# A change to a kernel

A Trainium2 kernel in raw Bass. Each change is traced through the code before it is run; then its result is given, and at the end why.

## The inputs

From the reference program:

~~~python
kernel_name = 'mk_adj_resnorm_d2_adj_r2_a75b9e'
~~~

The reference program's inputs, by name, type and shape:

~~~text
x: float32 [2048, 512]
adj: float32 [2048, 2048]
L0_gnn_W: float32 [8, 512, 64]
L0_gnn_a1: float32 [8, 64]
L0_gnn_a2: float32 [8, 64]
L0_gnn_W1: float32 [256, 512]
L0_gnn_b1: float32 [256]
L0_gnn_W2: float32 [128, 256]
L0_gnn_b2: float32 [128]
L0_gnn_W3: float32 [256, 128]
L0_gnn_b3: float32 [256]
L0_gnn_W4: float32 [512, 256]
L0_gnn_b4: float32 [512]
L1_gnn_rel_pair_index: int32 [10000, 2]
L1_gnn_Wq: float32 [512, 512]
L1_gnn_bq: float32 [512]
L1_gnn_Wk: float32 [512, 512]
L1_gnn_bk: float32 [512]
~~~

## The kernel

This version passes the check below. Parts that the changes do not touch are left out, as marked.

~~~python
import concourse.bass as bass
from concourse import mybir
from contextlib import ExitStack
F32 = mybir.dt.float32
BF16 = mybir.dt.bfloat16
I32 = mybir.dt.int32
ALU = mybir.AluOpType
ACT = mybir.ActivationFunctionType
AX = mybir.AxisListType
P = 128
N, F, H, DH = 2048, 512, 8, 64
NT = N // P
KT = F // P
BLK = 512
NB = N // BLK
TI = BLK // P
E1, E2, E3 = 256, 128, 256
EDGES = 10000
ET = 80
EP = EDGES // ET
TRASH = N * N
CH = 8
SPAN = 78.0
LOW = -44.0
EPS = 1e-5
DIAG = 1e-7
NP_BUF = 4
RING = 4
def build(nc, a):
    ds = bass.ds
    with ExitStack() as ctx:
        def sb(name, shape, dt=F32):
            return ctx.enter_context(nc.sbuf_tensor(name, shape, dt))
        def sem(name):
            return ctx.enter_context(nc.semaphore(name))
        def dram(name, shape, dt=F32):
            return nc.dram_tensor(name, shape, dt).ap()
# ... lines 38 to 45 left out
        U = sb("U", [P, NT, H, DH])
        xs = U[:, :, :, :].rearrange("p j h d -> p j (h d)")
        WT = sb("WT", [P, 52, P])
        arena = sb("arena", [P, 15872])
        ED = sb("ED", [P, NT, H])
# ... lines 51 to 55 left out
        e_col = sb("e_col", [P, NT, 2 * H])
        Wa = sb("Wa", [P, KT, 2 * H])
        bcol = sb("bcol", [P, 5])
        zero = sb("zero", [P, 144])
        ident = sb("ident", [P, P])
# ... lines 61 to 82 left out
        x_in = [arena[:, 6144 + 512 * u:6656 + 512 * u] for u in range(2)]
# ... lines 84 to 87 left out
        s_row = arena[0:H, 8704:10752]
        d_row = arena[0:H, 10752:12800]
        d_lim = sb("d_lim", [H, 4])
        d_diag = sb("d_diag", [H, H])
        f_row = arena[0:ET, 12800:12928]
        pair_rows = adjT[:, 0:10, :].rearrange("p a n -> p (a n)").bitcast(F32)
        raw = U[:, :, :, :].rearrange("p j h d -> p (j h d)")
        w_raw = raw[:, 0:6656]
        W1r = w_raw[:, 0:1024].rearrange("p (o n) -> p o n", o=2)
        W2r = w_raw[:, 1024:1280]
        W3r = w_raw[:, 1280:1536].rearrange("p (o n) -> p o n", o=2)
        W4r = w_raw[:, 1536:2560].rearrange("p (o n) -> p o n", o=4)
        Wqr = w_raw[:, 2560:4608].rearrange("p (o n) -> p o n", o=4)
        Wkr = w_raw[:, 4608:6656].rearrange("p (o n) -> p o n", o=4)
        chunks = ([(W1r[:, o, k * P:(k + 1) * P]) for k in range(4) for o in range(2)]
                  + [W2r[:, k * P:(k + 1) * P] for k in range(2)]
                  + [W3r[:, o, :] for o in range(2)]
# ... lines 105 to 107 left out
        W1T = [WT[:, 2 * k:2 * k + 2, :].rearrange("p o n -> p (o n)") for k in range(4)]
        W2T = [WT[:, 8 + k, :] for k in range(2)]
# ... lines 110 to 120 left out
        z1T = arena[:, 8704:12800].rearrange("p (o n) -> p o n", o=2)
        z2T = arena[:, 12800:14848]
# ... lines 123 to 149 left out
        Z = tab[:, 464:592]
# ... lines 151 to 160 left out
        A = [arena[:, 512 * u:512 * u + 512] for u in range(4)]
# ... lines 162 to 164 left out
        ps = ctx.enter_context(nc.psum_tensor("ps", [P, 8, 512], F32))
        psb = ps[:, :, :].rearrange("p b n -> p (b n)").bitcast(BF16).rearrange("p (b n) -> p b n", b=8)
        consts = sem("consts")
        pairs_in = sem("pairs_in")
        w_in = sem("w_in")
        wh_in = sem("wh_in")
        small_in = sem("small_in")
        b4_in_s = sem("b4_in_s")
        bqk_in = sem("bqk_in")
# ... lines 174 to 183 left out
        wt_sb = sem("wt_sb")
        x_in_s = [sem(f"x_in_s{u}") for u in range(2)]
# ... lines 186 to 195 left out
        r_arg = sem("r_arg")
        r_ready = sem("r_ready")
        ed_ready = sem("ed_ready")
        u_ready = sem("u_ready")
# ... lines 200 to 207 left out
        P_ready = sem("P_ready")
# ... lines 209 to 211 left out
        den_ready = sem("den_ready")
        rden_ready = sem("rden_ready")
        att_ev = sem("att_ev")
# ... lines 215 to 219 left out
        z2_ps, z2_sb = sem("z2_ps"), sem("z2_sb")
# ... lines 221 to 272 left out
                   + [(adj_sb, 3), (adj_dg, 1), (att_ev, 1), (z1_sb, 4), (qk_sb, 2), (x1T_sb, 2), (x1_kept, 2), (P_free, NP_BUF), (A_ready, 4), (A_free, 4), (o_ev, 8)]
                   + [(s, 16) for s in qk_dma + out_dma])
        CHUNKS = ET // CH
        block = ctx.enter_context(nc.Block())
        @block.sync
        def _(sp):
            sp.wait_ge(consts, 1)
# ... lines 280 to 282 left out
                             a["W"][:, k * P:(k + 1) * P, :].rearrange("h p d -> p h d")).then_inc(wh_in, 16)
            for u, name in enumerate(("a1", "a2")):
                sp.dma_start(a_in[u], a[name].rearrange("h d -> (h d)").partition_broadcast(P)).then_inc(wh_in, 16)
            sp.dma_start(W1r, a["W1"].rearrange("(o p) n -> p o n", p=P)).then_inc(w_in, 16)
            sp.dma_start(W2r, a["W2"]).then_inc(w_in, 16)
            sp.dma_start(W3r, a["W3"].rearrange("(o p) n -> p o n", p=P)).then_inc(w_in, 16)
            sp.dma_start(W4r, a["W4"].rearrange("(o p) n -> p o n", p=P)).then_inc(w_in, 16)
            sp.dma_start(Wqr, a["Wq"].rearrange("(o p) n -> p o n", p=P)).then_inc(w_in, 16)
            sp.dma_start(Wkr, a["Wk"].rearrange("(o p) n -> p o n", p=P)).then_inc(w_in, 16)
            for u in range(2):
                sp.dma_start(x_in[u], a["x"][u * P:(u + 1) * P, :]).then_inc(x_in_s[u], 16)
            for c, name, n in ((0, "b1", 2), (2, "b2", 1), (3, "b3", 2)):
                for o in range(n):
                    sp.dma_start(bcol[:, c + o:c + o + 1],
                                 a[name][o * P:(o + 1) * P].unsqueeze(1)).then_inc(small_in, 16)
            sp.dma_start(b4_row[:, :], a["b4"].partition_broadcast(P)).then_inc(b4_in_s, 16)
            for w, name in enumerate(("bq", "bk")):
# ... lines 300 to 303 left out
            sp.dma_start(f_dram, f_row).then_inc(f_out, 16)
            sp.wait_ge(f_out, 16)
            sp.dma_start(pair_rows, f_dram.rearrange("t e -> (t e)").partition_broadcast(P)).then_inc(f_in, 16)
            def load_x(i, u):
                sp.wait_ge(xT_ps, i + (u - 1))
                sp.dma_start(x_in[u], a["x"][ds((i + u) * P, P), :]).then_inc(x_in_s[u], 16)
            def load_adj(i, u):
                sp.wait_ge(adj_cast, i + (u - 1))
                sp.dma_start(adj_raw[u], a["adj"][ds((i + u) * P, P), :]).then_inc(adj_in[u], 16)
# ... lines 313 to 319 left out
            with sp.Fori(NT // 4, NT // 2) as i_:
                for u in range(2):
                    load_adj(i_ * 2, u)
            sp.wait_ge(r_ready, 1)
            r_view = r_dram.rearrange("(g b u) n -> g u b n", b=NB, u=2)
            for h in range(H):
                sp.dma_start(r_view[h // 2, h % 2].unsqueeze(0),
                             s_row[h:h + 1, :].rearrange("p (b n) -> p b n", b=NB)).then_inc(r_out, 16)
            sp.wait_ge(r_out, 16 * H)
            for u in range(2):
                sp.dma_start(r_b[u], r_dram[u, :].partition_broadcast(P)).then_inc(r_in[u], 16)
            for k in range(4):
                sp.dma_start(d_dram[(60 + k) * P * BLK:(61 + k) * P * BLK, :].rearrange("(p m n) o -> p m (n o)", m=4, n=P),
                             zero[:, 0:P].unsqueeze(1).broadcast_to([P, 4, P])).then_inc(zeroed, 16)
            with sp.Fori(0, (NB * H - 2) // 2) as g_:
                g = g_ * 2
                for u in range(2):
                    sp.wait_ge(P_ready, (g + (u + 1)) * NT)
                    sp.dma_start(r_b[u], r_dram[ds(g + (u + 2), 1), :].rearrange("o n -> (o n)").partition_broadcast(P)
                                 ).then_inc(r_in[u], 16)
                for k in range(4):
                    sp.dma_start(d_dram[ds((g * 2 + k) * (P * BLK), P * BLK), :].rearrange("(p m n) o -> p m (n o)", m=4, n=P),
                                 zero[:, 0:P].unsqueeze(1).broadcast_to([P, 4, P])).then_inc(zeroed, 16)
            sp.wait_ge(us_ready, 2 * H)
            sp.dma_start(xs, a["x"].rearrange("(t p) n -> p t n", p=P)).then_inc(x_res_in, 16)
# ... lines 345 to 364 left out
        def _(pool):
            nc.gpsimd.memset(pairs[:, :], 0).then_inc(consts, 1)
            nc.gpsimd.memset(zero[:, :], 0.0).then_inc(consts, 1)
            nc.gpsimd.memset(ones[:, :], 1.0).then_inc(consts, 1)
            nc.gpsimd.memset(cst[:, 0:1], EPS).then_inc(consts, 1)
            nc.gpsimd.memset(cst[:, 1:2], LOW).then_inc(consts, 1)
            nc.gpsimd.memset(cst[:, 2:3], DIAG).then_inc(consts, 1)
            nc.gpsimd.memset(ident[:, :], 0.0).then_inc(consts, 1)
            nc.gpsimd.memset(tri, 1.0).then_inc(consts, 1)
            pool.wait_ge(consts, 8)
            nc.gpsimd.affine_select(ident[:, :], ident[:, :], [[-1, P]], ALU.not_equal, 1.0,
                                    base=0, channel_multiplier=1).then_inc(consts, 1)
            nc.gpsimd.affine_select(tri, tri, [[-1, P]], ALU.is_gt, 0.0,
                                    base=0, channel_multiplier=1).then_inc(consts, 1)
            nc.gpsimd.iota(biota[:, :], [[1, P]], 0, 0, allow_small_or_imprecise_dtypes=True).then_inc(consts, 1)
            nc.gpsimd.iota(eid[:, :], [[1, ET]], 0, ET).then_inc(consts, 1)
            pool.wait_ge(consts, 12)
            nc.gpsimd.tensor_copy(identb[:, :], ident[:, :]).then_inc(consts, 1)
            for s, n in credits:
                pool.sem_inc(s, n)
            pool.wait_ge(idx_ready, 1)
            pool.wait_ge(consts, 13)
            for t in range(ET):
                if t:
                    pool.wait_ge(t_out, 16 * t)
                nc.gpsimd.indirect_dma_start(
                    out=t_dram, out_offset=bass.IndirectOffsetOnAxis(ap=tidx[:, t:t + 1], axis=0),
                    in_=eid[:, t:t + 1], in_offset=None).then_inc(t_out, 16)
            pool.wait_ge(t_out, 16 * ET)
            adj_flat = a["adj"].rearrange("i (j o) -> (i j) o", o=1)
            for t in range(ET):
                nc.gpsimd.indirect_dma_start(
                    out=t_got[:, t:t + 1], out_offset=None, in_=t_dram,
                    in_offset=bass.IndirectOffsetOnAxis(ap=tidx[:, t:t + 1], axis=0)).then_inc(t_in, 16)
                nc.gpsimd.indirect_dma_start(
                    out=adj_got[:, t:t + 1], out_offset=None, in_=adj_flat,
                    in_offset=bass.IndirectOffsetOnAxis(ap=fn_i[:, t:t + 1], axis=0)).then_inc(aj_in, 16)
            for w in range(2):
                pool.wait_ge(qk_dma[w], 16 * (NT + 1))
            pool.wait_ge(x1_kept, NT + 2)
            pool.wait_ge(sq_done, 2 * NT)
            for t in range(ET):
                if t >= RING:
                    pool.wait_ge(rows_used, t - RING + 1)
                nc.gpsimd.indirect_dma_start(
                    out=k_rows[t % RING], out_offset=None, in_=k_dram,
                    in_offset=bass.IndirectOffsetOnAxis(ap=obj_i[:, t:t + 1], axis=0)).then_inc(k_in[t % RING], 16)
                nc.gpsimd.indirect_dma_start(
                    out=q_rows[t % RING], out_offset=None, in_=q_dram,
                    in_offset=bass.IndirectOffsetOnAxis(ap=sub_i[:, t:t + 1], axis=0)).then_inc(q_in[t % RING], 16)
            pool.wait_ge(didx_ready, 1)
            pool.wait_ge(zeroed, 16 * 64)
            for t in range(ET):
                if t % CH == 0:
                    pool.wait_ge(v_ready, 2 + t // CH + 1)
                nc.gpsimd.indirect_dma_start(
                    out=d_dram, out_offset=bass.IndirectOffsetOnAxis(ap=didx[:, t:t + 1], axis=0),
                    in_=v_e[:, t:t + 1], in_offset=None).then_inc(d_out, 16)
        @block.tensor
        def _(pe):
            mm, tr = nc.tensor.matmul, nc.tensor.transpose
            pe.wait_ge(consts, 13)
            pe.wait_ge(fn_ready, 1)
            tr(ps[0:ET, 7, 0:P], fn_f, ident[:, :]).then_inc(fn_ps, 1)
            pe.wait_ge(w_in, 16 * 6)
            for g in range(13):
                pe.wait_ge(wt_sb, g + 1)
                for k in range(4):
                    last = tr(ps[:, g % 2, k * P:(k + 1) * P], chunks[4 * g + k], ident[:, :])
# ... lines 434 to 437 left out
            def x_transposed(i):
                for u in range(2):
                    pe.wait_ge(x_in_s[u], i * 8 + 16)
                    pe.wait_ge(xT_sb, i + (u + 1))
                    for k in range(KT):
                        last = tr(ps[:, 2 + u, k * P:(k + 1) * P], x_in[u][:, k * P:(k + 1) * P], ident[:, :])
                    last.then_inc(xT_ps, 1)
            def x_products(i):
                for u in range(2):
                    pe.wait_ge(xT_sb, i + (u + 3))
                    pe.wait_ge(wh_sb, i + (u + 1))
                    pe.wait_ge(e_sb, i + (u + 1))
                    for k in range(KT):
                        mm(ps[:, 4 + u, :], xT[u][:, k * P:(k + 1) * P], W_in[:, k, :], start=(k == 0), stop=(k == KT - 1))
                    for k in range(KT):
                        last = mm(ps[:, 6 + u, 0:2 * H], xT[u][:, k * P:(k + 1) * P], Wa[:, k, :],
                                  start=(k == 0), stop=(k == KT - 1))
                    last.then_inc(wh_ps, 1)
            def adj_transposed(i, u):
                pe.wait_ge(adj_cast, i + (u + 1))
                for half in range(2):
                    pe.wait_ge(adj_sb, (i + u) * 2 + (half + 2))
                    for k in range(8):
                        j = half * 8 + k
                        last = tr(psb[:, half, k * P:(k + 1) * P], adj_b[u][:, j * P:(j + 1) * P], identb[:, :])
                    last.then_inc(adj_ps, 1)
            with pe.Fori(0, NT // 4) as i_:
                x_transposed(i_ * 2)
                x_products(i_ * 2)
            pe.wait_ge(wt_sb, 2 + 13)
            with pe.Fori(0, NT // 4) as i_:
                x_transposed(i_ * 2 + NT // 2)
                adj_transposed(i_ * 2, 0)
# ... lines 471 to 481 left out
                last.then_inc(rows_ps, 1)
            pe.wait_ge(d_ready, 1)
            mm(ps[:, 6, 0:H], ones[:, :], d_diag[:, :], start=True, stop=True).then_inc(d_ps, 1)
            with pe.Fori(NT // 4, NT // 2) as i_:
                for u in range(2):
                    adj_transposed(i_ * 2, u)
            pe.wait_ge(rows_sb, 8)
            for k in range(8):
                last = mm(ps[:, 2 + k // 4, (k % 4) * P:(k % 4 + 1) * P], ones[:, :], ones[:, :], start=True, stop=True)
            last.then_inc(bank_set, 1)
            with pe.Fori(0, H // 2) as hp:
                with pe.Fori(0, NB // 2) as b2:
                    for v in range(2):
                        m = hp * NB + b2 * 2 + v
                        pe.wait_ge(att_ev, m * 2 + 1)
                        for u in range(2):
                            pe.wait_ge(us_ready, hp * 4 + (2 * u + 2))
                            for j in range(NT):
                                pe.wait_ge(P_ready, m * (2 * NT) + (u * NT + j + 1))
                                mm(ps[:, 2 * v + u, :], Us[u][:, j, :], Pw[j % NP_BUF], start=(j == 0),
                                   stop=(j == NT - 1)).then_inc(P_free, 1)
            pe.wait_ge(wt_sb, 2 + 13)
            with pe.Fori(0, NB // 2) as b2:
                for v in range(2):
                    b = b2 * 2 + v
                    pe.wait_ge(enc_ready, b * 4 + 6)
                    for o in range(2):
                        pe.wait_ge(z1_sb, b * 2 + (o + 1))
                        for k in range(KT):
                            last = mm(ps[:, 2 + 2 * v + o, :], W1T[k][:, o * P:(o + 1) * P],
                                      encT[:, k, ds(b * BLK, BLK)], start=(k == 0), stop=(k == KT - 1))
                        last.then_inc(z1_ps, 1)
            for b in range(NB):
                pe.wait_ge(z1_sb, 4 + 2 * b + 2)
                for k in range(2):
                    last = mm(ps[:, 6 + b % 2, :], W2T[k], z1T[:, k, b * BLK:(b + 1) * BLK], start=(k == 0), stop=(k == 1))
                last.then_inc(z2_ps, 1)
                if b >= 1:
                    pe.wait_ge(z2_sb, b)
            pe.wait_ge(z1_sb, 4 + 2 * NB)
            for b in range(NB):
                pe.wait_ge(z2_sb, b + 1)
                if b == 0:
                    pe.wait_ge(z2_sb, NB)
                if b >= 2:
                    pe.wait_ge(z3_sb, 2 * (b - 1))
# ... lines 528 to 540 left out
            def x1_transposed(t, u):
                pe.wait_ge(x1_ready, t + 1)
                pe.wait_ge(x1T_sb, t + 1)
                for k in range(KT):
                    last = tr(ps[:, 2 + u, k * P:(k + 1) * P], y[u][:, k * P:(k + 1) * P], ident[:, :])
                last.then_inc(x1T_ps, 1)
            def q_and_k(t, u, more=True):
                pe.wait_ge(x1T_sb, t + 3)
                for w, wT in enumerate((WqT, WkT)):
                    pe.wait_ge(qk_sb, t * 2 + (w + 1))
                    for k in range(KT):
                        last = mm(ps[:, 4 + w, :], x1T[u][:, k * P:(k + 1) * P], wT[k],
                                  start=(k == 0), stop=(k == KT - 1))
                    last.then_inc(qk_ps, 1)
                    if w == 0 and more:
                        x1_transposed(t + 1, 1 - u)
# ... lines 557 to 598 left out
            pe.wait_ge(c_ready, 1)
            tr(ps[0:NT, 0, 0:P], c_col, ident[:, :]).then_inc(c_ps, 1)
            pe.wait_ge(t9_ready, 1)
            pe.wait_ge(mg_sb, 2 + CHUNKS)
# ... lines 603 to 626 left out
        def _(act):
            fn = nc.scalar.activation
            act.wait_ge(fn_ps, 1)
            nc.scalar.copy(f_row, ps[0:ET, 7, 0:P]).then_inc(f_row_ready, 1)
            for g in range(13):
                act.wait_ge(wt_ps, g + 1)
                nc.scalar.copy(WT[:, 4 * g:4 * g + 4, :].rearrange("p t n -> p (t n)"), ps[:, g % 2, :]).then_inc(wt_sb, 1)
            def x_copies(i):
                for u in range(2):
                    act.wait_ge(xT_ps, i + (u + 1))
                    act.wait_ge(wh_ps, i + (u + 1))
                    nc.scalar.copy(xT[u], ps[:, 2 + u, :]).then_inc(xT_sb, 1)
            def wh_copies(i):
                for u in range(2):
                    act.wait_ge(wh_ps, i + (u + 3))
                    nc.scalar.copy(U[:, ds(i + u, 1), :, :].rearrange("p o h d -> p (o h d)"),
                                   ps[:, 4 + u, :]).then_inc(wh_sb, 1)
                    nc.scalar.copy(e_col[:, ds(i + u, 1), :], ps[:, 6 + u, 0:2 * H]).then_inc(e_sb, 1)
            def adj_cast_and_sum(i, u):
                act.wait_ge(adj_in[u], i * 8 + 16)
                act.wait_ge(adj_sb, (i + u) * 2 + 1)
                fn(adj_b[u], adj_raw[u], ACT.Copy, accum_out=adj_sum[:, ds(i + u, 1)]).then_inc(adj_cast, 1)
            with act.Fori(0, NT // 4) as i_:
                x_copies(i_ * 2)
# ... lines 651 to 656 left out
            for g in range(4):
                act.wait_ge(rows_ps, g + 1)
                nc.scalar.copy(s_row[:, g * BLK:(g + 1) * BLK], ps[0:H, 2 + 2 * (g % 2), :]).then_inc(rows_sb, 1)
                nc.scalar.copy(d_row[:, g * BLK:(g + 1) * BLK], ps[0:H, 3 + 2 * (g % 2), :]).then_inc(rows_sb, 1)
            with act.Fori(NT // 4, 3 * NT // 8) as i_:
                for u in range(2):
                    adj_cast_and_sum(i_ * 2, u)
            act.wait_ge(r_arg, 1)
            fn(s_row, s_row, ACT.Exp, scale=0.8).then_inc(r_ready, 1)
            act.wait_ge(shift_ready, 1)
            fn(q_col[:, :, :], e_col[:, :, H:2 * H], ACT.Exp, scale=-0.8).then_inc(ed_ready, 1)
            fn(ED[:, :, :], e_col[:, :, H:2 * H], ACT.Exp).then_inc(ed_ready, 1)
            with act.Fori(3 * NT // 8, NT // 2) as i_:
                for u in range(2):
                    adj_cast_and_sum(i_ * 2, u)
            act.wait_ge(u_ready, NT)
            act.wait_ge(r_out, 16 * H)
            def sources(hp, u):
                h = hp * 2 + u
                nc.scalar.copy(Us[u][:, :, u * DH:u * DH + DH], U[:, :, ds(h, 1), :].rearrange("p j o d -> p (j o) d")).then_inc(us_ready, 1)
                nc.scalar.copy(Us[u][:, :, (1 - u) * DH:(2 - u) * DH], ED[:, :, ds(h, 1)].broadcast_to([P, NT, DH])).then_inc(us_ready, 1)
            def denominators(m, v):
                act.wait_ge(P_free, m * (2 * NT) + NP_BUF)
                act.wait_ge(att_ev, m * 2 + 1)
                nc.scalar.copy(den[0:DH, :], ps[DH:P, 2 * (1 - v), :]).then_inc(den_ready, 1)
                nc.scalar.copy(den[DH:P, :], ps[0:DH, 2 * (1 - v) + 1, :]).then_inc(den_ready, 1)
            def pair_denominators(hp):
                with act.Fori(0, NB // 2) as b2:
                    for v in range(2):
                        denominators(hp * NB + b2 * 2 + v, v)
# ... lines 687 to 692 left out
                    act.wait_ge(P_free, hp * (NB * 2 * NT) + ((NB * 2 - 1 + u) * NT + NP_BUF))
                    sources(hp + 1, u)
            pair_denominators(H // 2 - 1)
            denominators(H // 2 * NB, 0)
            act.wait_ge(small_in, 16 * 5)
            with act.Fori(0, NB) as b:
                for k in range(KT):
                    act.wait_ge(min_ready, b * 4 + (k + 1))
                    fn(ebuf[:, k % 2, :], ebuf[:, k % 2, :], ACT.Exp).then_inc(exp_ready, 1)
            with act.Fori(0, NB // 2) as b2:
                for v in range(2):
                    b = b2 * 2 + v
                    for o in range(2):
                        act.wait_ge(z1_ps, b * 2 + (o + 1))
                        fn(z1T[:, o, ds(b * BLK, BLK)], ps[:, 2 + 2 * v + o, :], ACT.Relu,
                           bias=bcol[:, o:o + 1]).then_inc(z1_sb, 1)
            for b in range(NB):
                act.wait_ge(z2_ps, b + 1)
                fn(z2T[:, b * BLK:(b + 1) * BLK], ps[:, 6 + b % 2, :], ACT.Relu, bias=bcol[:, 2:3]).then_inc(z2_sb, 1)
            for b in range(NB):
                for o in range(2):
                    act.wait_ge(z3_ps, b * 2 + o + 1)
                    fn(z3T[:, o, b * BLK:(b + 1) * BLK], ps[:, 2 + 2 * (b % 2) + o, :], ACT.Relu,
                       bias=bcol[:, 3 + o:4 + o]).then_inc(z3_sb, 1)
            act.wait_ge(var_ready, NT)
            fn(rstd[:, :], var[:, :, 1], ACT.Ln, bias=cst[:, 0:1]).then_inc(ln_ready, 1)
            act.wait_ge(ln_ready, 1)
            fn(rstd[:, :], rstd[:, :], ACT.Exp, scale=-0.5).then_inc(rstd_ready, 1)
            with act.Fori(0, NT // 2) as t2:
                for u in range(2):
                    t = t2 * 2 + u
                    act.wait_ge(x1T_ps, t + 1)
                    nc.scalar.copy(x1T[u], ps[:, 2 + u, :]).then_inc(x1T_sb, 1)
                    nc.scalar.copy(xs[:, ds(t, 1), :], y[u]).then_inc(x1_kept, 1)
            act.wait_ge(sq_ready, 1)
            fn(glob[0:1, 2:3], glob[0:1, 2:3], ACT.Ln).then_inc(g1_ready, 1)
            act.wait_ge(g_all, 1)
            fn(glob[:, 5:6], ps[:, 3, 0:1], ACT.Exp, scale=0.5).then_inc(bound_ready, 1)
            act.wait_ge(beta_ready, 1)
            with act.Fori(0, CHUNKS) as c:
                act.wait_ge(e1_arg, c + 1)
                fn(e1[:, ds(c * (CH * H), CH * H)], e1[:, ds(c * (CH * H), CH * H)], ACT.Exp, scale=glob[:, 3:4],
                   bias=cst[:, 1:2]).then_inc(e1_ready, 1)
                act.wait_ge(oh_used, c + 3)
                nc.scalar.copy(ObT[:, ds(c * CH, CH), :].rearrange("p t e -> p (t e)"),
                               ps[:, 2:4, :].rearrange("p b n -> p (b n)")).then_inc(obT_sb, 1)
            act.wait_ge(lse_arg, 1)
            fn(base, base, ACT.Ln).then_inc(lse_ready, 1)
            act.wait_ge(m_ready, 1)
            fn(dterm, Z, ACT.Exp, scale=-1.0, bias=cst[:, 2:3]).then_inc(tabs_ready, 1)
            fn(base, Z, ACT.Exp, scale=-1.0).then_inc(tabs_ready, 1)
            act.wait_ge(p_arg, 1)
            fn(m_e, m_e, ACT.Exp).then_inc(p_exp, 1)
            act.wait_ge(c_ps, 1)
            nc.scalar.copy(c_row, ps[0:NT, 0, 0:P]).then_inc(c_row_ready, 1)
# ... lines 748 to 756 left out
        def _(dve):
            v = nc.vector
            own = [0]
            def own_step(ins):
                own[0] += 1
                ins.then_inc(dve_own, 1)
                dve.wait_ge(dve_own, own[0])
# ... lines 764 to 782 left out
            for k in range(KT):
                for w in range(2):
                    own_step(v.tensor_tensor(wa_tmp, W_in[:, k, :], a_in[w], ALU.mult))
                    v.tensor_reduce(Wa[:, k, w * H:(w + 1) * H], wa_tmp.rearrange("p (h d) -> p h d", h=H),
                                    AX.X, ALU.add).then_inc(wa_ready, 1)
                    dve.wait_ge(wa_ready, 2 * k + w + 1)
            dve.wait_ge(f_in, 16)
# ... lines 790 to 799 left out
            def adj_copies(i, u):
                dve.wait_ge(adj_cast, i + (u + 1))
                dve.wait_ge(adj_dg, i + (u + 1))
                v.scalar_tensor_tensor(out=junk0, in0=adj_b[u].rearrange("p (j n) -> p j n", n=P)[:, ds(i + u, 1), :]
                                       .rearrange("p o n -> p (o n)"), scalar=1.0, in1=identb[:, :], op0=ALU.mult,
                                       op1=ALU.mult, accum_out=adj_diag[:, ds(i + u, 1)]).then_inc(adj_dg, 1)
                for half in range(2):
                    dve.wait_ge(adj_ps, (i + u) * 2 + (half + 1))
                    v.tensor_copy(adjT[:, half * 8:half * 8 + 8, ds((i + u) * P, P)],
                                  psb[:, half, :].rearrange("p (j n) -> p j n", n=P)).then_inc(adj_sb, 1)
# ... lines 810 to 814 left out
            own_step(v.tensor_reduce(d_lim[:, 1:2], d_row, AX.X, ALU.min))
            own_step(v.tensor_tensor(d_lim[:, 2:3], d_lim[:, 0:1], d_lim[:, 1:2], ALU.subtract))
            v.tensor_scalar(d_diag[:, :], ident[0:H, 0:H], d_lim[:, 0:1], None, ALU.mult).then_inc(d_ready, 1)
            own_step(v.tensor_scalar(s_row, s_row, d_lim[:, 0:1], 0.0, ALU.add, ALU.max))
            v.tensor_scalar(s_row, s_row, d_lim[:, 2:3], None, ALU.min).then_inc(r_arg, 1)
            dve.wait_ge(d_ps, 1)
            v.tensor_tensor(e_col[:, :, H:2 * H], e_col[:, :, H:2 * H],
                            ps[:, 6, 0:H].unsqueeze(1).broadcast_to([P, NT, H]), ALU.subtract).then_inc(shift_ready, 1)
            with dve.Fori(NT // 4, NT // 2) as i_:
                for u in range(2):
                    adj_copies(i_ * 2, u)
            dve.wait_ge(ed_ready, 2)
            for j in range(NT):
                v.tensor_tensor(U[:, j, :, :], U[:, j, :, :],
                                ED[:, j, :].unsqueeze(2).broadcast_to([P, H, DH]), ALU.mult).then_inc(u_ready, 1)
            dve.wait_ge(bqk_in, 32)
            dve.wait_ge(bank_set, 1)
            def divide(m, w, step):
                if step == 0:
                    dve.wait_ge(den_ready, m * 2 + 2)
                if step < 4:
                    part = slice(step * P, (step + 1) * P)
                    v.reciprocal(den[:, part], den[:, part]).then_inc(rden_ready, 1)
                else:
                    u = step - 4
                    rows = slice(u * DH, (u + 1) * DH)
                    dve.wait_ge(rden_ready, m * 4 + 4)
                    v.tensor_tensor(enc_all[rows, ds(m * BLK, BLK)], ps[rows, 2 * (1 - w) + u, :], den[rows, :],
                                     ALU.mult).then_inc(att_ev, 1)
            at_slot = {8: 0, 10: 1, 12: 2, 14: 3, 17: 4, 19: 5}
            with dve.Fori(0, H // 2) as hp:
                with dve.Fori(0, NB // 2) as b2:
                    for w in range(2):
                        b = b2 * 2 + w
                        m = hp * NB + b
                        for u in range(2):
                            dve.wait_ge(r_in[u], m * 16 + 16)
                            for j in range(NT):
# ... lines 853 to 855 left out
                                v.scalar_tensor_tensor(out=Pw[j % NP_BUF], in0=r_b[u],
                                                        scalar=q_col[:, j, ds(hp * 2 + u, 1)],
                                                        in1=adjT[:, j, ds(b * BLK, BLK)], op0=ALU.max,
                                                        op1=ALU.mult).then_inc(P_ready, 1)
            for step in range(6):
                divide(H // 2 * NB, 0, step)
            dve.wait_ge(att_ev, NB * H + 3)
            with dve.Fori(0, NB) as b:
                for k in range(KT):
                    dve.wait_ge(enc_ready, b * 4 + (k + 1))
                    v.tensor_scalar(ebuf[:, k % 2, :], encT[:, k, ds(b * BLK, BLK)], 0.0, None, ALU.min).then_inc(min_ready, 1)
                    if k % 2:
                        for s in (k - 1, k):
                            dve.wait_ge(exp_ready, b * 4 + (s + 1))
                            v.scalar_tensor_tensor(out=encT[:, s, ds(b * BLK, BLK)], in0=ebuf[:, s % 2, :], scalar=-1.0,
                                                   in1=encT[:, s, ds(b * BLK, BLK)], op0=ALU.add,
                                                   op1=ALU.max).then_inc(enc_ready, 1)
            dve.wait_ge(b4_in_s, 16)
            dve.wait_ge(x_res_in, 16)
            v.tensor_tensor(xs, xs, b4_row[:, :].unsqueeze(1).broadcast_to([P, NT, F]), ALU.add).then_inc(b4_added, 1)
            dve.wait_ge(b4_added, 1)
            for t in range(NT):
                dve.wait_ge(z4_ps, t + 1)
                v.tensor_tensor(xs[:, t, :], ps[:, 6 + t % 2, :], xs[:, t, :], ALU.add).then_inc(y_ready, 1)
                dve.wait_ge(y_ready, t + 1)
                v.bn_stats(stats[:, t, :], xs[:, t, :]).then_inc(st_ready, 1)
# ... lines 882 to 885 left out
            def normalised(t, u):
                dve.wait_ge(x1_kept, t + 1)
                v.tensor_scalar(y[u], xs[:, ds(t, 1), :].rearrange("p o n -> p (o n)"),
                                var[:, ds(t, 1), 0:1].rearrange("p o n -> p (o n)"),
                                rstd[:, ds(t, 1)], ALU.subtract, ALU.mult).then_inc(x1_ready, 1)
            def q_and_k_biased(t):
                for w in range(2):
                    dve.wait_ge(qk_ps, t * 2 + (w + 1))
                    dve.wait_ge(qk_dma[w], t * 16 + 16)
                    v.tensor_tensor(qk_out[w], ps[:, 4 + w, :], bqk[:, w, :], ALU.add).then_inc(qk_sb, 1)
                    dve.wait_ge(qk_sb, t * 2 + (w + 3))
                    v.tensor_tensor(prod[w], qk_out[w], qk_out[w], ALU.mult).then_inc(sq_done, 1)
                    dve.wait_ge(sq_done, t * 2 + (w + 1))
                    v.tensor_reduce(norms[:, w, ds(t * H, H)], prod[w].rearrange("p (h d) -> p h d", h=H), AX.X,
                                    ALU.add).then_inc(norm_done, 1)
            for u in range(2):
                normalised(u, u)
# ... lines 903 to 939 left out
            def one_hot(c, u, vals, nh):
                one_hot_b(c, u)
                weighted(c, u, vals, nh).then_inc(oh_ready, 1)
            def one_hot_b(c, u):
                v.tensor_tensor(Ob[u], biota[:, :].unsqueeze(1).broadcast_to([P, CH, P]),
                                b_f[:, ds(c * CH, CH)].unsqueeze(2).broadcast_to([P, CH, P]),
                                ALU.is_equal).then_inc(oh_ready, 1)
            def weighted(c, u, vals, nh):
                return v.tensor_tensor(Wc[u][:, 0:CH * NT * nh].rearrange("p (t k h) -> p t k h", t=CH, k=NT),
                                       vals[:, ds(c * CH, CH), :].unsqueeze(2).broadcast_to([P, CH, NT, nh]),
                                       Oa[:, ds(c * CH, CH), :].unsqueeze(3).broadcast_to([P, CH, NT, nh]), ALU.mult)
# ... lines 951 to 1049 left out
            def aggregator(b, jq):
                for u in range(4):
                    n = b * NT + jq * 4 + u
                    dve.wait_ge(A_free, n + 1)
                    v.tensor_tensor(A[u], adjT[:, ds(jq * 4 + u, 1), ds(b * BLK, BLK)].rearrange("p o n -> p (o n)"),
                                    c_b[:, ds(b * BLK, BLK)], ALU.mult).then_inc(A_tmp, 1)
                    dve.wait_ge(A_tmp, n + 1)
                    dve.wait_ge(d_slot[u], b * 64 + jq * 16 + 16)
                    v.tensor_tensor(A[u], A[u], d_in[u], ALU.add).then_inc(A_ready, 1)
# ... lines 1059 to 1084 left out
_INS = {"x": "x", "adj": "adj", "W": "L0_gnn_W", "a1": "L0_gnn_a1", "a2": "L0_gnn_a2",
# ... lines 1086 to 1088 left out
def kernel(**inputs):
# ... lines 1090 to 1095 left out
    for short, name in _INS.items():
        arr = _np.ascontiguousarray(inputs[name])
        arrays[f"in_{short}"] = arr
        args[short] = nc.dram_tensor(f"in_{short}", arr.shape, _mybir.dt.from_np(arr.dtype), kind="ExternalInput").ap()
    args["out"] = nc.dram_tensor("out_0", (N, F), F32, kind="ExternalOutput").ap()
# ... lines 1101 to 1104 left out
~~~

## The check

Each version is built for the chip and then run in the instruction-level simulator with its race detector on. The run must end, and the outputs must be finite and agree with the reference within bounds. A version can fail by a data race, a semaphore race, a deadlock, NaN or inf, wrong values, a read of memory that it has not written, or a refusal by the build. The simulator fills memory that was never written with NaN and refuses most reads of bytes that still belong to an earlier tile.

## Change 1, to the kernel above

~~~diff
--- before.py
+++ after.py
@@ -92,13 +92,13 @@
         f_row = arena[0:ET, 12800:12928]
         pair_rows = adjT[:, 0:10, :].rearrange("p a n -> p (a n)").bitcast(F32)
         raw = U[:, :, :, :].rearrange("p j h d -> p (j h d)")
-        w_raw = raw[:, 0:6656]
+        w_raw = raw[:, 0:2560]
         W1r = w_raw[:, 0:1024].rearrange("p (o n) -> p o n", o=2)
         W2r = w_raw[:, 1024:1280]
         W3r = w_raw[:, 1280:1536].rearrange("p (o n) -> p o n", o=2)
         W4r = w_raw[:, 1536:2560].rearrange("p (o n) -> p o n", o=4)
-        Wqr = w_raw[:, 2560:4608].rearrange("p (o n) -> p o n", o=4)
-        Wkr = w_raw[:, 4608:6656].rearrange("p (o n) -> p o n", o=4)
+        Wqr = arena[:, 12928:14976].rearrange("p (o n) -> p o n", o=4)
+        Wkr = WT[:, 36:52, :].rearrange("p t n -> p (t n)").rearrange("p (o n) -> p o n", o=4)
         chunks = ([(W1r[:, o, k * P:(k + 1) * P]) for k in range(4) for o in range(2)]
                   + [W2r[:, k * P:(k + 1) * P] for k in range(2)]
                   + [W3r[:, o, :] for o in range(2)]
@@ -167,6 +167,9 @@
         consts = sem("consts")
         pairs_in = sem("pairs_in")
         w_in = sem("w_in")
+        wqk_in = sem("wqk_in")
+        wqk_ps = sem("wqk_ps")
+        wqk_sb = sem("wqk_sb")
         wh_in = sem("wh_in")
         small_in = sem("small_in")
         b4_in_s = sem("b4_in_s")
@@ -273,6 +276,7 @@
                    + [(adj_sb, 3), (adj_dg, 1), (att_ev, 1), (z1_sb, 4), (qk_sb, 2), (x1T_sb, 2), (x1_kept, 2), (P_free, NP_BUF), (A_ready, 4), (A_free, 4), (o_ev, 8)]
                    + [(s, 16) for s in qk_dma + out_dma])
         CHUNKS = ET // CH
+        WB = 5
         block = ctx.enter_context(nc.Block())
         @block.sync
         def _(sp):
@@ -283,14 +287,12 @@
                              a["W"][:, k * P:(k + 1) * P, :].rearrange("h p d -> p h d")).then_inc(wh_in, 16)
             for u, name in enumerate(("a1", "a2")):
                 sp.dma_start(a_in[u], a[name].rearrange("h d -> (h d)").partition_broadcast(P)).then_inc(wh_in, 16)
+            for u in range(2):
+                sp.dma_start(x_in[u], a["x"][u * P:(u + 1) * P, :]).then_inc(x_in_s[u], 16)
             sp.dma_start(W1r, a["W1"].rearrange("(o p) n -> p o n", p=P)).then_inc(w_in, 16)
             sp.dma_start(W2r, a["W2"]).then_inc(w_in, 16)
             sp.dma_start(W3r, a["W3"].rearrange("(o p) n -> p o n", p=P)).then_inc(w_in, 16)
             sp.dma_start(W4r, a["W4"].rearrange("(o p) n -> p o n", p=P)).then_inc(w_in, 16)
-            sp.dma_start(Wqr, a["Wq"].rearrange("(o p) n -> p o n", p=P)).then_inc(w_in, 16)
-            sp.dma_start(Wkr, a["Wk"].rearrange("(o p) n -> p o n", p=P)).then_inc(w_in, 16)
-            for u in range(2):
-                sp.dma_start(x_in[u], a["x"][u * P:(u + 1) * P, :]).then_inc(x_in_s[u], 16)
             for c, name, n in ((0, "b1", 2), (2, "b2", 1), (3, "b3", 2)):
                 for o in range(n):
                     sp.dma_start(bcol[:, c + o:c + o + 1],
@@ -304,6 +306,8 @@
             sp.dma_start(f_dram, f_row).then_inc(f_out, 16)
             sp.wait_ge(f_out, 16)
             sp.dma_start(pair_rows, f_dram.rearrange("t e -> (t e)").partition_broadcast(P)).then_inc(f_in, 16)
+            sp.dma_start(Wqr, a["Wq"].rearrange("(o p) n -> p o n", p=P)).then_inc(wqk_in, 16)
+            sp.dma_start(Wkr, a["Wk"].rearrange("(o p) n -> p o n", p=P)).then_inc(wqk_in, 16)
             def load_x(i, u):
                 sp.wait_ge(xT_ps, i + (u - 1))
                 sp.dma_start(x_in[u], a["x"][ds((i + u) * P, P), :]).then_inc(x_in_s[u], 16)
@@ -426,8 +430,8 @@
             pe.wait_ge(consts, 13)
             pe.wait_ge(fn_ready, 1)
             tr(ps[0:ET, 7, 0:P], fn_f, ident[:, :]).then_inc(fn_ps, 1)
-            pe.wait_ge(w_in, 16 * 6)
-            for g in range(13):
+            pe.wait_ge(w_in, 16 * 4)
+            for g in range(WB):
                 pe.wait_ge(wt_sb, g + 1)
                 for k in range(4):
                     last = tr(ps[:, g % 2, k * P:(k + 1) * P], chunks[4 * g + k], ident[:, :])
@@ -464,7 +468,7 @@
             with pe.Fori(0, NT // 4) as i_:
                 x_transposed(i_ * 2)
                 x_products(i_ * 2)
-            pe.wait_ge(wt_sb, 2 + 13)
+            pe.wait_ge(wt_sb, 2 + WB)
             with pe.Fori(0, NT // 4) as i_:
                 x_transposed(i_ * 2 + NT // 2)
                 adj_transposed(i_ * 2, 0)
@@ -482,10 +486,16 @@
                 last.then_inc(rows_ps, 1)
             pe.wait_ge(d_ready, 1)
             mm(ps[:, 6, 0:H], ones[:, :], d_diag[:, :], start=True, stop=True).then_inc(d_ps, 1)
-            with pe.Fori(NT // 4, NT // 2) as i_:
-                for u in range(2):
-                    adj_transposed(i_ * 2, u)
             pe.wait_ge(rows_sb, 8)
+            pe.wait_ge(wqk_in, 32)
+            for first in (4 * WB + 16, 4 * WB):
+                for k in range(16):
+                    last = tr(ps[:, 2 + k // 4, (k % 4) * P:(k % 4 + 1) * P], chunks[first + k], ident[:, :])
+                last.then_inc(wqk_ps, 1)
+                with pe.Fori(*((NT // 4, 3 * NT // 8) if first > 4 * WB else (3 * NT // 8, NT // 2))) as i_:
+                    for u in range(2):
+                        adj_transposed(i_ * 2, u)
+                pe.wait_ge(wqk_sb, 4 if first > 4 * WB else 8)
             for k in range(8):
                 last = mm(ps[:, 2 + k // 4, (k % 4) * P:(k % 4 + 1) * P], ones[:, :], ones[:, :], start=True, stop=True)
             last.then_inc(bank_set, 1)
@@ -500,7 +510,6 @@
                                 pe.wait_ge(P_ready, m * (2 * NT) + (u * NT + j + 1))
                                 mm(ps[:, 2 * v + u, :], Us[u][:, j, :], Pw[j % NP_BUF], start=(j == 0),
                                    stop=(j == NT - 1)).then_inc(P_free, 1)
-            pe.wait_ge(wt_sb, 2 + 13)
             with pe.Fori(0, NB // 2) as b2:
                 for v in range(2):
                     b = b2 * 2 + v
@@ -508,13 +517,13 @@
                     for o in range(2):
                         pe.wait_ge(z1_sb, b * 2 + (o + 1))
                         for k in range(KT):
-                            last = mm(ps[:, 2 + 2 * v + o, :], W1T[k][:, o * P:(o + 1) * P],
+                            last = mm(ps[:, 4 + 2 * v + o, :], W1T[k][:, o * P:(o + 1) * P],
                                       encT[:, k, ds(b * BLK, BLK)], start=(k == 0), stop=(k == KT - 1))
                         last.then_inc(z1_ps, 1)
             for b in range(NB):
                 pe.wait_ge(z1_sb, 4 + 2 * b + 2)
                 for k in range(2):
-                    last = mm(ps[:, 6 + b % 2, :], W2T[k], z1T[:, k, b * BLK:(b + 1) * BLK], start=(k == 0), stop=(k == 1))
+                    last = mm(ps[:, b % 2, :], W2T[k], z1T[:, k, b * BLK:(b + 1) * BLK], start=(k == 0), stop=(k == 1))
                 last.then_inc(z2_ps, 1)
                 if b >= 1:
                     pe.wait_ge(z2_sb, b)
@@ -628,7 +637,7 @@
             fn = nc.scalar.activation
             act.wait_ge(fn_ps, 1)
             nc.scalar.copy(f_row, ps[0:ET, 7, 0:P]).then_inc(f_row_ready, 1)
-            for g in range(13):
+            for g in range(WB):
                 act.wait_ge(wt_ps, g + 1)
                 nc.scalar.copy(WT[:, 4 * g:4 * g + 4, :].rearrange("p t n -> p (t n)"), ps[:, g % 2, :]).then_inc(wt_sb, 1)
             def x_copies(i):
@@ -658,17 +667,20 @@
                 act.wait_ge(rows_ps, g + 1)
                 nc.scalar.copy(s_row[:, g * BLK:(g + 1) * BLK], ps[0:H, 2 + 2 * (g % 2), :]).then_inc(rows_sb, 1)
                 nc.scalar.copy(d_row[:, g * BLK:(g + 1) * BLK], ps[0:H, 3 + 2 * (g % 2), :]).then_inc(rows_sb, 1)
-            with act.Fori(NT // 4, 3 * NT // 8) as i_:
-                for u in range(2):
-                    adj_cast_and_sum(i_ * 2, u)
-            act.wait_ge(r_arg, 1)
-            fn(s_row, s_row, ACT.Exp, scale=0.8).then_inc(r_ready, 1)
             act.wait_ge(shift_ready, 1)
+            fn(ED[:, :, :], e_col[:, :, H:2 * H], ACT.Exp).then_inc(ed_ready, 1)
             fn(q_col[:, :, :], e_col[:, :, H:2 * H], ACT.Exp, scale=-0.8).then_inc(ed_ready, 1)
-            fn(ED[:, :, :], e_col[:, :, H:2 * H], ACT.Exp).then_inc(ed_ready, 1)
-            with act.Fori(3 * NT // 8, NT // 2) as i_:
-                for u in range(2):
-                    adj_cast_and_sum(i_ * 2, u)
+            for step, tile in enumerate((36, 20)):
+                act.wait_ge(wqk_ps, step + 1)
+                for g in range(4):
+                    nc.scalar.copy(WT[:, tile + 4 * g:tile + 4 * g + 4, :].rearrange("p t n -> p (t n)"),
+                                   ps[:, 2 + g, :]).then_inc(wqk_sb, 1)
+                if step == 1:
+                    act.wait_ge(r_arg, 1)
+                    fn(s_row, s_row, ACT.Exp, scale=0.8).then_inc(r_ready, 1)
+                with act.Fori((2 + step) * NT // 8, (3 + step) * NT // 8) as i_:
+                    for u in range(2):
+                        adj_cast_and_sum(i_ * 2, u)
             act.wait_ge(u_ready, NT)
             act.wait_ge(r_out, 16 * H)
             def sources(hp, u):
@@ -693,22 +705,25 @@
                     act.wait_ge(P_free, hp * (NB * 2 * NT) + ((NB * 2 - 1 + u) * NT + NP_BUF))
                     sources(hp + 1, u)
             pair_denominators(H // 2 - 1)
-            denominators(H // 2 * NB, 0)
-            act.wait_ge(small_in, 16 * 5)
-            with act.Fori(0, NB) as b:
+            def elu_exp(b):
                 for k in range(KT):
                     act.wait_ge(min_ready, b * 4 + (k + 1))
                     fn(ebuf[:, k % 2, :], ebuf[:, k % 2, :], ACT.Exp).then_inc(exp_ready, 1)
+            elu_exp(0)
+            denominators(H // 2 * NB, 0)
+            with act.Fori(1, NB) as b:
+                elu_exp(b)
+            act.wait_ge(small_in, 16 * 5)
             with act.Fori(0, NB // 2) as b2:
                 for v in range(2):
                     b = b2 * 2 + v
                     for o in range(2):
                         act.wait_ge(z1_ps, b * 2 + (o + 1))
-                        fn(z1T[:, o, ds(b * BLK, BLK)], ps[:, 2 + 2 * v + o, :], ACT.Relu,
+                        fn(z1T[:, o, ds(b * BLK, BLK)], ps[:, 4 + 2 * v + o, :], ACT.Relu,
                            bias=bcol[:, o:o + 1]).then_inc(z1_sb, 1)
             for b in range(NB):
                 act.wait_ge(z2_ps, b + 1)
-                fn(z2T[:, b * BLK:(b + 1) * BLK], ps[:, 6 + b % 2, :], ACT.Relu, bias=bcol[:, 2:3]).then_inc(z2_sb, 1)
+                fn(z2T[:, b * BLK:(b + 1) * BLK], ps[:, b % 2, :], ACT.Relu, bias=bcol[:, 2:3]).then_inc(z2_sb, 1)
             for b in range(NB):
                 for o in range(2):
                     act.wait_ge(z3_ps, b * 2 + o + 1)
@@ -815,18 +830,21 @@
             own_step(v.tensor_reduce(d_lim[:, 1:2], d_row, AX.X, ALU.min))
             own_step(v.tensor_tensor(d_lim[:, 2:3], d_lim[:, 0:1], d_lim[:, 1:2], ALU.subtract))
             v.tensor_scalar(d_diag[:, :], ident[0:H, 0:H], d_lim[:, 0:1], None, ALU.mult).then_inc(d_ready, 1)
-            own_step(v.tensor_scalar(s_row, s_row, d_lim[:, 0:1], 0.0, ALU.add, ALU.max))
-            v.tensor_scalar(s_row, s_row, d_lim[:, 2:3], None, ALU.min).then_inc(r_arg, 1)
             dve.wait_ge(d_ps, 1)
             v.tensor_tensor(e_col[:, :, H:2 * H], e_col[:, :, H:2 * H],
                             ps[:, 6, 0:H].unsqueeze(1).broadcast_to([P, NT, H]), ALU.subtract).then_inc(shift_ready, 1)
+            own_step(v.tensor_scalar(s_row, s_row, d_lim[:, 0:1], 0.0, ALU.add, ALU.max))
+            v.tensor_scalar(s_row, s_row, d_lim[:, 2:3], None, ALU.min).then_inc(r_arg, 1)
+            dve.wait_ge(ed_ready, 2)
             with dve.Fori(NT // 4, NT // 2) as i_:
                 for u in range(2):
                     adj_copies(i_ * 2, u)
-            dve.wait_ge(ed_ready, 2)
-            for j in range(NT):
-                v.tensor_tensor(U[:, j, :, :], U[:, j, :, :],
-                                ED[:, j, :].unsqueeze(2).broadcast_to([P, H, DH]), ALU.mult).then_inc(u_ready, 1)
+                    for k in range(2):
+                        j = i_ * 4 + (2 * u + k - NT)
+                        v.tensor_tensor(U[:, ds(j, 1), :, :].rearrange("p o h d -> p (o h) d"),
+                                        U[:, ds(j, 1), :, :].rearrange("p o h d -> p (o h) d"),
+                                        ED[:, ds(j, 1), :].rearrange("p o h -> p (o h)").unsqueeze(2).broadcast_to([P, H, DH]),
+                                        ALU.mult).then_inc(u_ready, 1)
             dve.wait_ge(bqk_in, 32)
             dve.wait_ge(bank_set, 1)
             def divide(m, w, step):
@@ -857,10 +875,7 @@
                                                         scalar=q_col[:, j, ds(hp * 2 + u, 1)],
                                                         in1=adjT[:, j, ds(b * BLK, BLK)], op0=ALU.max,
                                                         op1=ALU.mult).then_inc(P_ready, 1)
-            for step in range(6):
-                divide(H // 2 * NB, 0, step)
-            dve.wait_ge(att_ev, NB * H + 3)
-            with dve.Fori(0, NB) as b:
+            def elu(b):
                 for k in range(KT):
                     dve.wait_ge(enc_ready, b * 4 + (k + 1))
                     v.tensor_scalar(ebuf[:, k % 2, :], encT[:, k, ds(b * BLK, BLK)], 0.0, None, ALU.min).then_inc(min_ready, 1)
@@ -870,6 +885,14 @@
                             v.scalar_tensor_tensor(out=encT[:, s, ds(b * BLK, BLK)], in0=ebuf[:, s % 2, :], scalar=-1.0,
                                                    in1=encT[:, s, ds(b * BLK, BLK)], op0=ALU.add,
                                                    op1=ALU.max).then_inc(enc_ready, 1)
+            dve.wait_ge(att_ev, 2 * (H // 2 * NB) + 1)
+            dve.wait_ge(P_ready, NB * H * NT)
+            with dve.Fori(0, NB - 1) as b:
+                elu(b)
+            for step in range(6):
+                divide(H // 2 * NB, 0, step)
+            dve.wait_ge(att_ev, NB * H + 3)
+            elu(NB - 1)
             dve.wait_ge(b4_in_s, 16)
             dve.wait_ge(x_res_in, 16)
             v.tensor_tensor(xs, xs, b4_row[:, :].unsqueeze(1).broadcast_to([P, NT, F]), ALU.add).then_inc(b4_added, 1)
~~~

### Trace

**Step 1. The hunks in order.**
- `w_raw` shrinks to 2560 columns of `U`. `Wqr` moves to `arena[:, 12928:14976]`, and `Wkr` to `WT[:, 36:52, :]`.
- New semaphores `wqk_in`, `wqk_ps`, `wqk_sb`, and `WB = 5`.
- SP: `x_in` loads move earlier. The Wq/Wk loads move after the `pair_rows` load and count on `wqk_in`.
- PE: 5 weight groups instead of 13. Wk and Wq are transposed into banks 2..5 around two halves of the adjacency loop. z1 goes to banks 4..7 and z2 to banks 0, 1.
- ACT: mirrored weight copies. `ED`/`q_col` exps come before the casts, and the `s_row` exp after the second weight copy. `elu_exp(0)` comes before the last `denominators`.
- DVE: the shift precedes the `s_row` clamp, the `U` products join the adjacency loop, and `elu` for blocks 0..2 precedes the last `divide`.

**Step 2. Chunk counts and places.** The chunk list holds 8 + 2 + 2 chunks, then W4, Wq, Wk, for the 52 tiles of `WT`. Hence W4 has 8 and `4 * WB` = 20 is the first Wq chunk; 36 is the first Wk chunk. `Wkr` is 16·128 = 2048 columns, viewed as 4 × 512. `Wqr` ends at 14976, below 15872. Both shapes fit.

**Step 3. Does the in-place Wk transpose destroy its source?** PE issues 16 transposes from `Wkr`, and only the last increments `wqk_ps`. Matmuls complete in program order, as the Trainium skill's TensorE page states. ACT waits `wqk_ps` ≥ 1, then overwrites `WT[:, 36:52]`, so every read is finished. For Wq the destination is tiles 20..35 and the source is arena, so nothing overlaps. Both loads share `wqk_in`, but PE waits for the full 32, so no partial count is trusted.

**Step 4. Banks 2..5 around the weight transposes.** The last readers are the eight ACT row copies; `pe.wait_ge(rows_sb, 8)` now stands before the transposes. Wq reuses the banks after `wqk_sb` ≥ 4, the four Wk copies. The ones-matmuls on banks 2, 3 come after `wqk_sb` ≥ 8. `adj_transposed` uses banks 0, 1 only, and the DVE read of bank 6 is elsewhere.

**Step 5. Can the four engines lock?** PE gives `d_ps` once DVE gives `d_ready`; DVE then gives `shift_ready`. ACT runs the two exps, giving `ed_ready` = 2, so DVE enters its loop. PE transposes Wk without needing ACT beyond `rows_sb`; ACT copies and casts i = 8..11 (`Fori(4, 6)`), matching PE's `Fori(4, 6)`. PE then needs `wqk_sb` ≥ 4, already given, and transposes Wq. ACT copies, takes `r_arg` (set by DVE before its loop) and casts 12..15. PE's second range is 6..8. SP's `load_adj` finishes on `adj_cast` before it waits for `r_ready`, which ACT gives before casting 12. Every wait has an earlier giver.

**Step 6. The `U` products.** j = i_·4 + 2u + k − 16. For i_ = 4 this gives 0..3, for i_ = 5 gives 4..7, and for i_ = 7 gives 12..15. Sixteen `u_ready` increments result, as ACT's `u_ready` ≥ NT asks. `ED` is complete by the `ed_ready` wait that now precedes the loop; ACT wrote `U` before it in its in-order queue. The operand shapes are [P, 8, 64] on all three sides.

**Step 7. Is `Wqr` alive when its arena bytes are reused?** f_row ends at column 12928, z2T starts at 12800 much later, and d_row ends at 12800. SP's `r_b` load waits for `r_ready`, which ACT now gives after `wqk_ps` ≥ 2, so a reuse by `r_b` would be ordered. Lines 84–87 and 123–164 are partly left out, so an early tenant such as `W_in` cannot be excluded or asserted. WT tiles 36..51 had no earlier use in the printed code.

**Step 8. The early `elu`.** `att_ev` starts at 1 and each of 16 in-loop divides adds 2, so 33 is reached at the end of m = 15; the new wait asks 2·16 + 1 = 33. Divide m stores the preceding block. Block b = 2 of the last head pair is attention block 14, stored by divide 15, so elu 0..2 has its inputs. The last divide stores block 15, which is b = 3, and `elu(3)` stands after `att_ev` ≥ 35.

ACT order is `elu_exp(0)`, `denominators(16, 0)`, `elu_exp(1..3)`. DVE order is elu 0, 1, 2, divide, elu 3. Divide needs `den_ready` = 34, given after `elu_exp(0)`; `elu_exp(3)` needs `min_ready` ≥ 13, given after divide. No cycle.

`ebuf`: is it shared with `Pw`, whose PE reads may still run? The wait `P_ready` ≥ 512 orders only DVE's own reads of `r_b` and writes of `Pw`. Where `ebuf` lies is left out; an overlap with `r_b` would be covered, one with `Pw` would not. This stays the largest residue.

**Step 9. The moved z banks.** z1(0) may start at `enc_ready` ≥ 6, before the last divide reads banks 2, 3; banks 4..7 avoid it, and attention uses only 0..3. Block 2 reuses bank 4 at `z1_sb` ≥ 5, that is 4 credits plus the first copy. z2 uses banks 0, 1, whose last reader is divide 15, ordered through `enc_ready`. z2(2) on bank 0 follows `z2_sb` ≥ 1. z3 on 2..5 follows `z1_sb` ≥ 12, and the block 3 z1 already implies divide 16 finished. z4 on 6, 7 follows the same `z1_sb` total. PE and ACT indices agree in each changed pair.

**Step 10. Removed waits and moved loads.** `wt_sb` ≥ 15 before z1 becomes `wt_sb` ≥ 7 earlier, covering tiles 0..19; Wq/Wk tiles are covered by `wqk_sb` ≥ 8. `small_in` still precedes the biased Relu. The earlier `x_in` loads keep their own semaphores. The dummy `denominators(0)` reads banks 2, 3; its link to `bank_set` lies in left-out lines which the diff does not change, and ACT's Wq copies precede that point.

**Step 11. Weighing.** No printed line yields a race, a lock or a wrong value. The riskiest new access is the early `ebuf` write before the final matmuls end, closed for DVE-owned memory by `dve.wait_ge(P_ready, NB * H * NT)`. Next is the Wq load into arena, where the placing of earlier tenants is unseen. The expectation is a pass, with doubt only on those overlays.

Verdict before the run: it passes the check (chance of passing: 77 in 100).

### Result

The version passed the check.

## Why change 1 passed

A near version failed with a data race:

~~~text
PsumBankConflict: PSUM bank conflict (core 0): PE WRITE(ps) and the earlier Activation READ(ps) both use PSUM bank 2, partitions 64-95, and nothing orders them: the earlier instruction is Activation instruction #142 and engine PE is only synchronized with Activation instructions through #141.
Prior Instruction I-4105 : ACT TensorCopy wait:S[att_ev]>=33 out=[dt.float32@den_set:[[512, 64], [1, 512]]] in=[dt.float32@ps_set+263168:[[4096, 64], [1, 512]]]  update:S[den_ready]++1
[cut]
~~~

From that version to this one:

~~~diff
--- before.py
+++ after.py
@@ -518,5 +518,5 @@
                         pe.wait_ge(z1_sb, b * 2 + (o + 1))
                         for k in range(KT):
-                            last = mm(ps[:, 2 + 2 * v + o, :], W1T[k][:, o * P:(o + 1) * P],
+                            last = mm(ps[:, 4 + 2 * v + o, :], W1T[k][:, o * P:(o + 1) * P],
                                       encT[:, k, ds(b * BLK, BLK)], start=(k == 0), stop=(k == KT - 1))
                         last.then_inc(z1_ps, 1)
@@ -524,5 +524,5 @@
                 pe.wait_ge(z1_sb, 4 + 2 * b + 2)
                 for k in range(2):
-                    last = mm(ps[:, 6 + b % 2, :], W2T[k], z1T[:, k, b * BLK:(b + 1) * BLK], start=(k == 0), stop=(k == 1))
+                    last = mm(ps[:, b % 2, :], W2T[k], z1T[:, k, b * BLK:(b + 1) * BLK], start=(k == 0), stop=(k == 1))
                 last.then_inc(z2_ps, 1)
                 if b >= 1:
@@ -720,9 +720,9 @@
                     for o in range(2):
                         act.wait_ge(z1_ps, b * 2 + (o + 1))
-                        fn(z1T[:, o, ds(b * BLK, BLK)], ps[:, 2 + 2 * v + o, :], ACT.Relu,
+                        fn(z1T[:, o, ds(b * BLK, BLK)], ps[:, 4 + 2 * v + o, :], ACT.Relu,
                            bias=bcol[:, o:o + 1]).then_inc(z1_sb, 1)
             for b in range(NB):
                 act.wait_ge(z2_ps, b + 1)
-                fn(z2T[:, b * BLK:(b + 1) * BLK], ps[:, 6 + b % 2, :], ACT.Relu, bias=bcol[:, 2:3]).then_inc(z2_sb, 1)
+                fn(z2T[:, b * BLK:(b + 1) * BLK], ps[:, b % 2, :], ACT.Relu, bias=bcol[:, 2:3]).then_inc(z2_sb, 1)
             for b in range(NB):
                 for o in range(2):
~~~

The easiest break is the z1 product, whose start now runs ahead of the last attention division. ACT issues `elu_exp(0)` before `denominators(H // 2 * NB, 0)`, and DVE runs `elu` for blocks 0 to 2 before the final `divide`. So `pe.wait_ge(enc_ready, b * 4 + 6)` for b = 0 can be met before attention block 15 has been read out of banks 2 and 3.

The near version wrote `ps[:, 2 + 2 * v + o, :]`, bank 2 for the first z1. Its message names an ACT copy with `S[att_ev]>=33`, which is m·2+1 for m = 16. Offset 263168 is 64·4096 + 2·512: partition 64, bank 2. It is the first copy in `denominators(16, 0)`, and nothing ordered PE after it. The PE instruction is cut; likely it is the first z1 matmul. The Trainium skill's PSUM page states the rule: two engines may not use one bank and quadrant at once.

Here `ps[:, 4 + 2 * v + o, :]` uses banks 4 to 7, while attention uses `2 * v + u`, banks 0 to 3. Since odd blocks then hold banks 6 and 7, z2 moves to `ps[:, b % 2, :]`; leaving it at 6 and 7 would let z2 write beside unfinished z1 reads (not run).

On a chip. No chip run of this version is shown, and a pass in the simulator leaves that open.

The trace in hindsight. The forecast was right. Step 9 decided it: z1 may start at `enc_ready` ≥ 6, before banks 2 and 3 are read out, and "banks 4..7 avoid it". It named only the final divide, while the near run's pair is PE against the ACT denominator copy; the same bank choice closes both.

Step 11 put the early `ebuf` write first, whereas the near run's fault lay at the z1 banks.

The pass settles, for the simulator, the doubts of steps 7 and 8 about arena tenants and where `ebuf` lies, and step 10's link between the dummy `denominators` and `bank_set`. Those steps rested on left-out lines.

To carry over. When a change lets a later product start before an earlier phase has been read out of PSUM, list every remaining reader of each bank on every engine, and move the product to banks that phase does not use. Then check the next user of the banks it moved into.
